# A change to a kernel

A Trainium2 kernel in Tile for eight cores. Each change is traced through the code before it is run; then its result is given, and at the end why.

## The inputs

From the reference program:

~~~python
kernel_name = 'mk_seq_postln_d1_jaxref_r8_38e36b'
~~~

The reference program's inputs, by name, type and shape, before any split over the cores:

~~~text
L0_attn_x: bfloat16 [32, 256, 128]
L0_attn_in_proj_w: bfloat16 [512, 128]
L0_attn_in_proj_b: bfloat16 [512]
L0_attn_conv_w: bfloat16 [256, 1, 4]
L0_attn_conv_b: bfloat16 [256]
L0_attn_A_log: bfloat16 [256, 16]
L0_attn_B_param: bfloat16 [256, 16]
L0_attn_C_param: bfloat16 [256, 16]
L0_attn_log_dt: bfloat16 [256]
L0_attn_out_proj_w: bfloat16 [128, 256]
L0_attn_out_proj_b: bfloat16 [128]
L0_ffn_shared_w1: bfloat16 [256, 128]
L0_ffn_shared_w2: bfloat16 [128, 256]
L0_ffn_expert_w1: bfloat16 [8, 256, 128]
L0_ffn_expert_w2: bfloat16 [8, 128, 256]
L0_ffn_router_w: bfloat16 [8, 128]
L0_ffn_ln_gamma: bfloat16 [128]
L0_ffn_ln_beta: bfloat16 [128]
~~~

## The kernel

This version passes the check below. Parts that the changes do not touch are left out, as marked.

~~~python
import concourse.bass as bass
from concourse import mybir
from concourse.masks import make_identity
BF = mybir.dt.bfloat16
F32 = mybir.dt.float32
ALU = mybir.AluOpType
ACTF = mybir.ActivationFunctionType
AX = mybir.AxisListType.X
PSUM = bass.MemoryType.PSUM
SHARD = ("core_a", "core_b", "hbm")
EPS = 1e-5
def input_shard_spec():
    return {
        "L0_attn_x": (SHARD, None, None),
        "L0_attn_A_log": (SHARD, None),
        "L0_attn_B_param": (SHARD, None),
        "L0_attn_C_param": (SHARD, None),
        "L0_attn_log_dt": (SHARD,),
        "L0_ffn_expert_w1": (SHARD, None, None),
        "L0_ffn_expert_w2": (SHARD, None, None),
    }
def kernel(tc, ins, outs):
    nc = tc.nc
# ... lines 24 to 32 stand in the diff
def _body(tc, nc, ins, out, cp, wk, psz, psa, psm):
    A = {k.replace("L0_attn_", "").replace("L0_ffn_", ""): v for k, v in ins.items()}
    kscr = nc.dram_tensor("kscr", [32, 320], BF)
    def sb(shape, dt, name):
        return cp.tile(shape, dt, name=name)
    EWall = sb([128, 8, 4, 128], BF, "EWall")
    U = [sb([128, 1024], BF, f"U{c}") for c in range(2)]
    Yr = [sb([128, 4, 256], BF, f"Yr{i}") for i in range(2)]
    OUTg = [sb([128, 8, 2, 128], BF, f"OUTg{b}") for b in range(4)]
    kpar = sb([4, 4, 128], BF, "kpar")
    ldt = sb([4, 8], BF, "ldt")
    xs = sb([128, 4, 2, 128], BF, "xs")
    wx = sb([128, 2, 2, 128], BF, "wx")
    cw = sb([128, 2, 4], BF, "cw")
    cb = sb([128, 2], BF, "cb")
    ib = sb([128, 2], BF, "ib")
    ibr = sb([1, 256], BF, "ibr")
    gb = sb([128, 2], BF, "gb")
    wq = sb([128, 2, 4, 128], BF, "wq")
    opw = sb([128, 256], BF, "opw")
    rw = sb([8, 128], BF, "rw")
    bo = sb([128, 128], BF, "bo")
    ipw = A["in_proj_w"]
    warm = sb([128, 512], BF, "warm")
    ident = sb([128, 128], BF, "ident")
    tau = sb([128, 256], F32, "tau")
    xT = sb([128, 4, 259], BF, "xT")
    ones1 = sb([1, 1], BF, "ones1")
    kmask = sb([128, 4, 32], BF, "kmask")
    kpad = sb([32, 320], BF, "kpad")
    onesm = sb([128, 128], BF, "onesm")
# ... lines 64 to 97 stand in the diff
            nc.scalar.activation(hT[:, 256:512], ph[:, 2:4].rearrange("p t k -> p (t k)"), ACTF.Identity,
                                 bias=gbf[:, 1:2], scale=gbf[:, 0:1])
        else:
# ... lines 101 to 196 stand in the diff
        nc.scalar.dma_start(out=ldt[:], in_=A["log_dt"].rearrange("(g c) -> g c", g=4))
        make_identity(nc, ident[:])
        nc.sync.dma_start(out=kpar[:, 0, :], in_=A["A_log"].rearrange("(g c) n -> g (c n)", g=4))
        nc.scalar.dma_start(out=cw[:].rearrange("p c t -> p (c t)"),
                            in_=A["conv_w"].rearrange("(p c) o t -> p (c o t)", c=2))
        nc.gpsimd.iota(tau[:], [[1, 256]], base=0, channel_multiplier=0, allow_small_or_imprecise_dtypes=True)
        nc.gpsimd.memset(xT[:, :, 0:3], 0.0)
        cctx = tc.collective(replica_groups=[list(range(8))], sems=5,
                             shared_outs=[EWall[:], U[0][:], U[1][:], Yr[0][:], Yr[1][:]])
        with cctx as cc:
            nc.sync.dma_start(out=wx[:, 0].rearrange("p c k -> p (c k)"),
                              in_=ipw[0:256, :].rearrange("(p c) k -> p (c k)", c=2))
            nc.sync.dma_start(out=kpar[:, 1, :], in_=A["B_param"].rearrange("(g c) n -> g (c n)", g=4))
            nc.sync.dma_start(out=kpar[:, 2, :], in_=A["C_param"].rearrange("(g c) n -> g (c n)", g=4))
            nc.gpsimd.dma_start(out=ib[:], in_=A["in_proj_b"][0:256].rearrange("(p c) -> p c", c=2))
            nc.gpsimd.dma_start(out=cb[:], in_=A["conv_b"].rearrange("(p c) -> p c", c=2))
            diag = sb([128, 2, 4, 128], BF, "diag")
            for ct in range(2):
                nc.gpsimd.tensor_tensor(diag[:, ct], ident[:].unsqueeze(1).broadcast_to([128, 4, 128]),
                                        cw[:, ct, :].unsqueeze(2).broadcast_to([128, 4, 128]), ALU.mult)
            nc.gpsimd.memset(kmask[:], 1.0)
            nc.gpsimd.affine_select(out=kmask[:], in_=kmask[:], pattern=[[128, 4], [-16, 32]], base=0,
                                    channel_multiplier=1, compare_op=ALU.is_ge, fill=0.0)
            nc.gpsimd.affine_select(out=kmask[:], in_=kmask[:], pattern=[[-128, 4], [16, 32]], base=15,
                                    channel_multiplier=-1, compare_op=ALU.is_ge, fill=0.0)
            nc.gpsimd.dma_start(out=ibr[:], in_=A["in_proj_b"][256:512].rearrange("(o d) -> o d", o=1))
            nc.gpsimd.memset(ones1[:], 1.0)
            nc.gpsimd.memset(kpad[:, 0:64], 0.0)
            nc.gpsimd.memset(onesm[:], 1.0 / 128)
            nc.gpsimd.memset(mhalf[:], -0.5)
            opb = sb([128, 8, 4, 8], BF, "opb")
            ibp = sb([1, 8, 4, 8], BF, "ibp")
            nc.sync.dma_start(out=wx[:, 1], in_=ipw[256:512, :].rearrange("(c p) k -> p c k", c=2))
            for o, (n1, n2) in enumerate((("expert_w1", "expert_w2"), ("shared_w1", "shared_w2"))):
                w1 = A[n1]
                w2 = A[n2]
                if o == 0:
                    w1 = w1.rearrange("e f d -> (e f) d")
                    w2 = w2.rearrange("e f d -> (e f) d")
                nc.sync.dma_start(out=wq[:, o, 0:2, :], in_=w1.rearrange("(h p) d -> p h d", h=2))
                nc.sync.dma_start(out=wq[:, o, 2:4, :].rearrange("p h d -> p (h d)"), in_=w2[:, :])
                if o == 0:
# ... lines 239 to 245 stand in the diff
            warmup(5)
            nc.vector.tensor_copy(kpar[:, 3, :].rearrange("g (c n) -> g c n", n=16),
                                  ldt[:].unsqueeze(2).broadcast_to([4, 8, 16]))
            kp2 = psm.tile([128, 4, 4], BF, name="kp2", tag="m")
            for i in (0, 3):
                nc.tensor.transpose(kp2[:, i, :], kpar[:, i, :], ident[0:4, 0:4])
            rate = sb([128, 4], F32, "rate")
            edt = sb([128, 4], F32, "edt")
            wgt = sb([128, 4], F32, "wgt")
            kps = sb([128, 4, 4], F32, "kps")
            nc.vector.tensor_copy(kps[:, 0::3, :], kp2[:, 0::3, :])
            nc.vector.tensor_tensor(rate[:], kps[:, 0, :], kps[:, 3, :], ALU.add)
            nc.scalar.activation(edt[:], kps[:, 3, :], ACTF.Exp)
            nc.scalar.activation(rate[:], rate[:], ACTF.Exp)
            kE = sb([128, 4, 256], BF, "kE")
            for g in range(4):
                nc.scalar.activation(kE[:, g, :], tau[:], ACTF.Exp, scale=rate[:, g:g + 1])
            WT = sb([128, 2, 4, 128], BF, "WT")
            W2T = sb([128, 8, 4, 8], BF, "W2T")
            def wtap(ct):
                pw = psm.tile([128, 4, 128], F32, name="pw", tag="m")
                nc.tensor.matmul(pw[:], wx[:, 0, ct, :], diag[:, ct], start=True, stop=True)
                if ct == 0:
                    nc.vector.tensor_copy(WT[:, ct], pw[:])
                else:
                    nc.scalar.copy(WT[:, ct], pw[:])
            for bp in range(2):
                px = psz.tile([128, 2, 2, 128], BF, name="px", tag="z")
                for b in range(2):
                    for tt in range(2):
                        nc.tensor.transpose(px[:, b, tt, :], xs[:, 2 * bp + b, tt, :], ident[:])
                nc.vector.tensor_copy(xT[:, 2 * bp:2 * bp + 2, 3:259].rearrange("k b (p t) -> k b p t", t=2),
                                      px[:].rearrange("k b t p -> k b p t"))
            klhs = sb([128, 4, 32], BF, "klhs")
            kp3 = psm.tile([128, 2, 4], BF, name="kp3", tag="m")
            for i in (1, 2):
                nc.tensor.transpose(kp3[:, i - 1, :], kpar[:, i, :], ident[0:4, 0:4])
            nc.vector.tensor_tensor(wgt[:], edt[:], kp3[:, 0, :], ALU.mult)
            warmup(1)
            wtap(0)
            nc.vector.tensor_tensor(wgt[:], wgt[:], kp3[:, 1, :], ALU.mult)
            nc.vector.tensor_tensor(klhs[:], kmask[:], wgt[:].unsqueeze(2).broadcast_to([128, 4, 32]), ALU.mult)
            warmup(1)
            wtap(1)
            cwf = sb([128, 2, 4], F32, "cwf")
            bu = sb([128, 2], F32, "bu")
            pc = sb([128, 2, 3], F32, "pc")
            cws = sb([128, 2], F32, "cws")
            nc.vector.tensor_tensor(cwf[:], cw[:], ib[:].unsqueeze(2).broadcast_to([128, 2, 4]), ALU.mult)
            nc.vector.tensor_copy(pc[:, :, 2:3], cwf[:, :, 0:1])
            nc.vector.tensor_reduce(cws[:], cwf[:], AX, ALU.add)
            nc.vector.tensor_tensor(pc[:, :, 1:2], pc[:, :, 2:3], cwf[:, :, 1:2], ALU.add)
            nc.vector.tensor_tensor(bu[:], cws[:], cb[:], ALU.add)
            nc.vector.tensor_tensor(pc[:, :, 0:1], pc[:, :, 1:2], cwf[:, :, 2:3], ALU.add)
            sc = sb([128, 2, 3], F32, "sc")
            hs = sb([128, 2, 3], F32, "hs")
            nhs = sb([128, 2, 3], F32, "nhs")
            EW = sb([128, 2, 4, 128], BF, "EW")
            qa = [sb([128, 4, 128], BF, f"qa{o}") for o in range(2)]
            qb = [sb([128, 4, 128], BF, f"qb{o}") for o in range(2)]
            def quant1(o):
                nc.vector.tensor_reduce(sc[:, o, 0:2], wq[:, o, 0:2, :], AX, ALU.add, apply_absolute_value=True)
                nc.vector.tensor_reduce(sc[:, o, 2:3], wq[:, o, 2:4, :].rearrange("p h d -> p (h d)"), AX, ALU.add,
                                        apply_absolute_value=True)
            def quant2(o):
                nc.vector.tensor_scalar(sc[:, o, 0:2], sc[:, o, 0:2], 1.0 / 128, EPS, ALU.mult, ALU.max)
                nc.vector.tensor_scalar(sc[:, o, 2:3], sc[:, o, 2:3], 1.0 / 256, EPS, ALU.mult, ALU.max)
                nc.vector.tensor_scalar(hs[:, o], sc[:, o], 0.5, None, ALU.mult)
                nc.vector.tensor_scalar(nhs[:, o], sc[:, o], -0.5, None, ALU.mult)
            def quant3(o, j):
                lo, hi = ((0, 1), (1, 2), (2, 4))[j]
                nc.vector.tensor_scalar(qa[o][:, lo:hi, :], wq[:, o, lo:hi, :], hs[:, o, j:j + 1], sc[:, o, j:j + 1],
                                        ALU.is_gt, ALU.mult)
                nc.vector.tensor_scalar(qb[o][:, lo:hi, :], wq[:, o, lo:hi, :], nhs[:, o, j:j + 1], sc[:, o, j:j + 1],
                                        ALU.is_lt, ALU.mult)
            def quant4(o):
                nc.vector.tensor_tensor(qa[o][:], qa[o][:], qb[o][:], ALU.subtract)
            def quant_t(o):
                pe = psm.tile([128, 4, 128], BF, name="pe", tag="m")
                for j in range(4):
                    nc.tensor.transpose(pe[:, j, :], qa[o][:, j, :], ident[:])
                nc.vector.tensor_copy(EW[:, o], pe[:])
            u = [sb([128, 4, 256], BF, f"u{c}") for c in range(2)]
            T = [sb([128, 8, 256], BF, f"T{q}") for q in range(2)]
            def loadT(eng, q, h):
                eng.dma_start(out=T[q][64 * h:64 * h + 64], in_=bass.AP(kscr[:, :].tensor, 1 + (16 * h + 8 * q) * 320,
                                                                        [[1, 64], [320, 8], [1, 256]]))
            def upart(ct, bp):
                pu = psz.tile([128, 2, 256], F32, name="pu", tag="z")
# ... lines 335 to 337 left out
                nc.vector.tensor_tensor(pu[:, :, 0:3], pu[:, :, 0:3], pc[:, ct, :].unsqueeze(1).broadcast_to([128, 2, 3]),
                                        ALU.subtract)
                nc.scalar.activation(u[ct][:, bp * 2:bp * 2 + 2, ::-1], pu[:], ACTF.Silu, bias=bu[:, ct:ct + 1])
            def usend(ct):
                return cc.remote_dma_broadcast_einops(
                    U[ct][:], u[ct][:].rearrange("p b t -> p (b t)"),
                    remote_sem=cc.sems[ct], rearrange="R (S a) f -> S (R a) f", sizes={"a": 16})
            upart(0, 0)
            kps2 = psm.tile([32, 256], F32, name="kps2", tag="m")
# ... lines 347 to 354 left out
            quant3(0, 0)
            upart(1, 0)
            quant3(0, 1)
            quant3(0, 2)
            upart(1, 1)
            uinc.append(usend(1))
            nc.sync.dma_start(out=rw[:], in_=A["router_w"][:, :])
            nc.sync.dma_start(out=bo[:], in_=A["out_proj_b"].rearrange("(o d) -> o d", o=1).broadcast_to([128, 128]))
# ... lines 363 to 367 left out
            pw2 = psm.tile([128, 2, 128], BF, name="pw2", tag="m")
            for ct in range(2):
                nc.tensor.transpose(pw2[:, ct, :], wx[:, 1, ct, :], ident[:])
            nc.vector.tensor_copy(W2T[:].rearrange("k i j r -> k r i j"),
                                  pw2[:].rearrange("k c (r i j) -> k (c r) i j", r=4, i=8))
            nc.gpsimd.iota(vidx[:], [[0, 4], [-1, 8]], base=8, channel_multiplier=0, allow_small_or_imprecise_dtypes=True)
            ibp4 = sb([1, 8, 4, 32], BF, "ibp4")
            nc.vector.tensor_copy(ibp4[:], ibp[:].rearrange("o i j r -> o i (j r)").unsqueeze(2).broadcast_to([1, 8, 4, 32]))
            pb2 = psm.tile([128, 8], F32, name="pb2", tag="m")
            for i in range(8):
                nc.tensor.matmul(pb2[:, i:i + 1], ibp4[:, i].rearrange("o b q -> o (b q)"), ones1[:], start=True, stop=True)
            b2 = sb([128, 8], F32, "b2")
            nc.vector.tensor_copy(b2[:], pb2[:])
            quant4(0)
            quant_t(0)
            gate2 = [sb([128, 2, 2, 256], BF, f"gate2{i}") for i in range(2)]
            def gates(q, h):
                pg = psz.tile([128, 2, 256], F32, name="pg", tag="z")
                for ii in range(2):
                    i = 4 * h + 2 * q + ii
                    for b in range(4):
                        nc.tensor.matmul(pg[32 * b:32 * b + 32, ii, :], W2T[:, i].rearrange("k j r -> k (j r)"),
                                         xT[:, b, 3:259], start=True, stop=True, tile_position=(0, 32 * b))
                for ii in range(2):
                    i = 4 * h + 2 * q + ii
                    nc.scalar.activation(gate2[q][:, h, ii], pg[:, ii], ACTF.Silu, bias=b2[:, i:i + 1])
            opb4 = sb([128, 8, 4, 32], BF, "opb4")
            nc.vector.tensor_copy(opb4[:], opb[:].rearrange("o i j r -> o i (j r)").unsqueeze(2).broadcast_to([128, 8, 4, 32]))
            UT = [sb([128, 4, 8, 4, 8], BF, f"UT{c}") for c in range(2)]
            idh = ident[:].rearrange("p (r h a) -> p h r a", r=8, h=2)
            idm = sb([128, 2, 64], BF, "idm")
            nc.vector.tensor_copy(idm[:].rearrange("p h (r a) -> p h r a", r=8), idh)
            cen = sb([128, 128], BF, "cen")
            nc.vector.tensor_tensor(cen[:], ident[:], onesm[:], ALU.subtract)
            def utrans(ct, kk):
                pt = psz.tile([128, 2, 4, 64], F32, name="pt", tag="z")
                for k2 in range(2):
                    k = 2 * kk + k2
                    for b in range(4):
                        s0 = b * 256 + (3 - k) * 64
                        for h in range(2):
                            nc.tensor.matmul(pt[64 * h:64 * h + 64, k2, b, :], U[ct][:, s0:s0 + 64], idm[:, h],
                                             start=True, stop=True, tile_position=(0, 64 * h))
                dst = UT[ct][:, 2 * kk:2 * kk + 2].rearrange("s k a b r -> s k b r a")
                src = pt[:].rearrange("s k b (r a) -> s k b r a", r=8)
                for k2 in range(2):
                    if kk == 0 or ct == 0:
                        nc.vector.tensor_copy(dst[:, k2], src[:, k2])
                    else:
                        nc.scalar.copy(dst[:, k2], src[:, k2])
            opT = sb([128, 8, 128], BF, "opT")
            def opw_t(h):
                po = psm.tile([128, 4, 128], F32, name="po", tag="m")
                for i in range(4):
                    nc.tensor.matmul(po[:, i, :], opb4[:, 4 * h + i].rearrange("o b q -> o (b q)"), cen[:], start=True,
                                     stop=True)
                nc.scalar.copy(opT[:, 4 * h:4 * h + 4], po[:])
            gates(0, 0)
            gates(0, 1)
            cc.wait_inc(cc.sems[0], uinc[0], acquire=[U[0][:]])
            utrans(0, 0)
            utrans(0, 1)
            gates(1, 0)
            gates(1, 1)
            quant1(1)
            quant2(1)
            cc.wait_inc(cc.sems[1], uinc[1], acquire=[U[1][:]])
            utrans(1, 0)
            utrans(1, 1)
            opw_t(0)
            opw_t(1)
            po2 = psm.tile([128, 8], BF, name="po2", tag="m")
            nc.tensor.transpose(po2[:], rw[:], ident[0:8, 0:8])
            rwT = sb([128, 8], BF, "rwT")
            nc.vector.tensor_copy(rwT[:], po2[:])
            bom = sb([128, 1], F32, "bom")
            nc.vector.tensor_reduce(bom[:], bo[:], AX, ALU.add)
            nc.vector.tensor_scalar(bom[:], bom[:], 1.0 / 128, None, ALU.mult)
            bo4 = sb([128, 2, 128], BF, "bo4")
            nc.vector.tensor_scalar(bo4[:], bo[:].unsqueeze(1).broadcast_to([128, 2, 128]), bom[:, 0:1], None, ALU.subtract)
# ... lines 448 to 454 stand in the diff
                pY = [psz.tile([128, 2, 256], F32, name="pY", tag="z") for _ in range(2)]
                for ii in range(2):
                    for k in range(4):
                        for j in range(4):
                            for h in range(2):
                                ap = 2 * (2 * q + ii) + j // 2
                                nc.tensor.matmul(
                                    pY[h][32 * j:32 * j + 32, ii, 64 * k:256],
                                    UT[j % 2][64 * h:64 * h + 64, k, ap].rearrange("s b r -> s (b r)"),
                                    T[q][64 * h:64 * h + 64, 4 * ii + j, 0:256 - 64 * k],
                                    start=(k == 0), stop=(k == 3), tile_position=(64 * h, 32 * j))
                nc.vector.tensor_copy(Ys[q][:, 0], pY[0][:])
                nc.scalar.copy(Ys[q][:, 1], pY[1][:])
                yinc.append(cc.remote_dma_broadcast_einops(
                    Yr[q][:].rearrange("p i t -> p (i t)"), Ys[q][:].rearrange("p h i t -> p (h i t)"),
                    remote_sem=cc.sems[2 + q], rearrange="R (j b S) f -> S (b j R) f", sizes={"j": 4, "b": 4}))
            einc = cc.remote_dma_broadcast_einops(
                EWall[:].rearrange("p r j k -> p r (j k)"), EW[:, 0].rearrange("p j k -> p (j k)"),
                remote_sem=cc.sems[4], repeat="R p f -> S p R f")
            prv = [psz.tile([128, 256], F32, name="pr", tag="z") for b in range(4)]
            for b in range(4):
                nc.tensor.matmul(prv[b][:], onesm[:], bo4[:].rearrange("o t d -> o (t d)"), start=True, stop=False)
# ... lines 477 to 482 stand in the diff
            for q in range(2):
                cc.wait_inc(cc.sems[2 + q], yinc[q], acquire=[Yr[q][:]])
                g = wk.tile([128, 4, 256], BF, name="g", tag="g")
                nc.vector.tensor_tensor(g[:], Yr[q][:], gate2[q][:].rearrange("p h i t -> p (h i) t"), ALU.mult)
                for h in range(2):
                    for ii in range(2):
                        for tt in range(2):
                            for b in range(4):
                                nc.tensor.matmul(prv[b][:, tt * 128:tt * 128 + 128], g[32 * b:32 * b + 32, 2 * h + ii, tt::2],
                                                 opT[32 * b:32 * b + 32, 4 * h + 2 * q + ii, :], start=False,
# ... lines 493 to 528 stand in the diff
                    nc.tensor.matmul(pz[:, f, :], W[:, f, :], rhs[:], start=True, stop=True)
                nc.scalar.activation(se[:], pz[:], ACTF.Silu)
            else:
                for f in range(2):
                    pz = psz.tile([128, N], F32, name="pz", tag="z")
                    nc.tensor.matmul(pz[:], W[:, f, :], rhs[:], start=True, stop=True)
                    nc.scalar.activation(se[:, f, :], pz[:], ACTF.Silu)
            st8[k, "se"] = se
        def w2(k):
# ... lines 538 to 581 stand in the diff
~~~

## The check

Each version is built for the chip and then run in the instruction-level simulator with its race detector on. The run must end, and the outputs must be finite and agree with the reference within bounds. A version can fail by a data race, a semaphore race, a deadlock, NaN or inf, wrong values, a read of memory that it has not written, or a refusal by the build. The simulator fills memory that was never written with NaN and refuses most reads of bytes that still belong to an earlier tile. Tile gives a tile its slot at its first write; tiles of one tag take their slots in the order in which the code first writes them, while other ready work may be reordered; a deadlock over slots is found when the kernel is built.

## Change 1, to the kernel above

~~~diff
--- before.py
+++ after.py
@@ -24,9 +24,10 @@
     with (
         tc.sbuf_pool(name="cst", bufs=1) as cp,
         tc.sbuf_pool(name="wk", bufs=2) as wk,
-        tc.tile_pool(name="psz", bufs=4, space=PSUM) as psz,
+        tc.tile_pool(name="psz", bufs=3, space=PSUM) as psz,
         tc.tile_pool(name="psa", bufs=2, space=PSUM) as psa,
         tc.tile_pool(name="psm", bufs=2, space=PSUM) as psm,
+        tc.manual_schedule(),
         nc.allow_non_contiguous_dma(reason="small parameter vectors, toeplitz reads"),
     ):
         _body(tc, nc, ins, outs[0], cp, wk, psz, psa, psm)
@@ -64,34 +65,46 @@
     mhalf = sb([128, 8], F32, "mhalf")
     vidx = sb([128, 4, 8], F32, "vidx")
     chunks = [(0, 2), (2, 1), (3, 1)]
-    hc = sb([128, 4, 2, 128], BF, "hc")
+    hc = sb([128, 8, 128], BF, "hc")
     C = [dict() for _ in chunks]
-    mv = [wk.tile([128, 2, 2], F32, name="mv", tag=f"mv{b}", bufs=1) for b in range(4)]
-    s = [wk.tile([128, 2], F32, name="s", tag=f"s{b}", bufs=1) for b in range(4)]
-    s1 = [wk.tile([128, 2], F32, name="s1", tag=f"s1{b}", bufs=1) for b in range(4)]
+    halves = [dict(), dict()]
+    for hd in halves:
+        for nm in ("mv", "va", "ve", "s", "s1"):
+            hd[nm] = sb([128, 4, 2] if nm == "mv" else [128, 4], F32, f"{nm}{id(hd) == id(halves[1])}")
     def stats(b):
+        hd = halves[b // 2]
         st = wk.tile([128, 2, 6], F32, name="st", tag="st")
-        va = wk.tile([128, 2], F32, name="va", tag="va")
         for t in range(2):
-            nc.vector.bn_stats(st[:, t, :], hc[:, b, t, :])
+            nc.vector.bn_stats(st[:, t, :], hc[:, 2 * b + t, :])
         for t in range(2):
-            nc.vector.bn_aggr(mv[b][:, t, :], st[:, t, :])
-        nc.vector.tensor_scalar(va[:], mv[b][:, :, 1], 1.0 + EPS, EPS * EPS, ALU.mult, ALU.add)
-        nc.gpsimd.tensor_tensor(s[b][:], va[:], mhalf[:, 0:2], ALU.pow)
-    def ln1(c):
+            nc.vector.bn_aggr(hd["mv"][:, 2 * (b % 2) + t, :], st[:, t, :])
+        if b % 2:
+            nc.vector.tensor_scalar(hd["va"][:], hd["mv"][:, :, 1], 1.0 + EPS, EPS * EPS, ALU.mult, ALU.add)
+            nc.gpsimd.tensor_tensor(hd["s"][:], hd["va"][:], mhalf[:, 0:4], ALU.pow)
+    def s1pow(h):
+        hd = halves[h]
+        nc.gpsimd.tensor_scalar(hd["ve"][:], hd["mv"][:, :, 1], EPS, None, ALU.add)
+        nc.gpsimd.tensor_tensor(hd["s1"][:], hd["ve"][:], mhalf[:, 0:4], ALU.pow)
+    def tiles(c):
         b0, nb = chunks[c]
-        n = 2 * nb
-        d = C[c]
-        ph = psm.tile([128, n, 128], F32, name="ph", tag="m")
-        for t in range(n):
-            b = b0 + t // 2
+        return range(2 * b0, 2 * b0 + 2 * nb)
+    def ln1_mm(c):
+        d = C[c]
+        n = len(tiles(c))
+        d["ph"] = psm.tile([128, n, 128], F32, name="ph", tag="m")
+        for i, t in enumerate(tiles(c)):
             dg = wk.tile([128, 128], BF, name="dg", tag="dg", bufs=4)
-            if c == 0 and t % 2:
-                nc.scalar.mul(dg[:], ident[:], s[b][:, t % 2:t % 2 + 1])
+            sc_ = halves[t // 4]["s"][:, t % 4:t % 4 + 1]
+            if c == 0 and i % 2:
+                nc.scalar.mul(dg[:], ident[:], sc_)
             else:
-                nc.vector.tensor_scalar(dg[:], ident[:], s[b][:, t % 2:t % 2 + 1], None, ALU.mult)
-            nc.tensor.matmul(ph[:, t, :], hc[:, b, t % 2, :], dg[:], start=True, stop=True)
-        hT = wk.tile([128, n * 128], BF, name="hT", tag=f"hT{c}", bufs=1)
+                nc.vector.tensor_scalar(dg[:], ident[:], sc_, None, ALU.mult)
+            nc.tensor.matmul(d["ph"][:, i, :], hc[:, t, :], dg[:], start=True, stop=True)
+    def ln1_hT(c):
+        d = C[c]
+        n = len(tiles(c))
+        ph = d["ph"]
+        hT = sb([128, n * 128], BF, f"hT{c}")
         if c == 0:
             nc.vector.tensor_scalar(hT[:, 0:256], ph[:, 0:2].rearrange("p t k -> p (t k)"), gbf[:, 0:1], gbf[:, 1:2],
                                     ALU.mult, ALU.add)
@@ -101,96 +114,115 @@
             nc.vector.tensor_scalar(hT[:], ph[:].rearrange("p t k -> p (t k)"), gbf[:, 0:1], gbf[:, 1:2],
                                     ALU.mult, ALU.add)
         d["hT"] = hT
-    def resid(c):
-        b0, nb = chunks[c]
-        d = C[c]
-        d["dx"] = []
-        with tc.issue_after(d["anchor"].ins):
-            for b in range(b0, b0 + nb):
-                ve = wk.tile([128, 2], F32, name="ve", tag="ve")
-                nc.gpsimd.tensor_scalar(ve[:], mv[b][:, :, 1], EPS, None, ALU.add)
-                nc.gpsimd.tensor_tensor(s1[b][:], ve[:], mhalf[:, 0:2], ALU.pow)
-                for t in range(2):
-                    dx = wk.tile([128, 128], BF, name="dx", tag="dx", bufs=4)
-                    nc.gpsimd.tensor_scalar(dx[:], ident[:], s1[b][:, t:t + 1], None, ALU.mult)
-                    d["dx"].append(dx)
-    def router1(c):
-        d = C[c]
-        n = 2 * chunks[c][1]
-        pl = psm.tile([128, n, 8], F32, name="pl", tag="m")
+    def logits(c):
+        d = C[c]
+        n = len(tiles(c))
+        d["pl"] = psm.tile([128, n, 8], F32, name="pl", tag="m")
         for t in range(n):
-            nc.tensor.matmul(pl[:, t, :], d["hT"][:, t * 128:(t + 1) * 128], rwT[:], start=True, stop=True)
-        lm = wk.tile([128, n], F32, name="lm", tag=f"lm{c}", bufs=1)
-        dl = wk.tile([128, n, 8], F32, name="dl", tag=f"dl{c}", bufs=1)
-        vv = wk.tile([128, n, 8], F32, name="vv", tag=f"vv{c}", bufs=1)
-        v = wk.tile([128, n], BF, name="v", tag=f"v{c}", bufs=1)
-        nc.vector.tensor_reduce(lm[:], pl[:], AX, ALU.max)
-        nc.vector.tensor_tensor(dl[:], pl[:], lm[:].unsqueeze(2).broadcast_to([128, n, 8]), ALU.subtract)
+            nc.tensor.matmul(d["pl"][:, t, :], d["hT"][:, t * 128:(t + 1) * 128], rwT[:], start=True, stop=True)
+    def route(c):
+        d = C[c]
+        n = len(tiles(c))
+        lm = sb([128, n], F32, f"lm{c}")
+        dl = sb([128, n, 8], F32, f"dl{c}")
+        vv = sb([128, n, 8], F32, f"vv{c}")
+        d["v"] = sb([128, n], BF, f"v{c}")
+        nc.vector.tensor_reduce(lm[:], d["pl"][:], AX, ALU.max)
+        nc.vector.tensor_tensor(dl[:], d["pl"][:], lm[:].unsqueeze(2).broadcast_to([128, n, 8]), ALU.subtract)
         nc.vector.scalar_tensor_tensor(vv[:], dl[:], 0.0, vidx[:, 0:n], ALU.is_ge, ALU.mult)
-        d["anchor"] = nc.vector.tensor_reduce(v[:], vv[:], AX, ALU.max)
-        d["v"], d["dl"] = v, dl
-        pv = psm.tile([128, n * 128], F32, name="pv", tag="m")
+        nc.vector.tensor_reduce(d["v"][:], vv[:], AX, ALU.max)
+        d["dl"] = dl
+    def spread_mm(c):
+        d = C[c]
+        n = len(tiles(c))
+        d["pv"] = psm.tile([128, n * 128], F32, name="pv", tag="m")
         for t in range(n):
-            nc.tensor.matmul(pv[:, t * 128:(t + 1) * 128], d["v"][:, t:t + 1].broadcast_to([128, 128]), ident[:],
+            nc.tensor.matmul(d["pv"][:, t * 128:(t + 1) * 128], d["v"][:, t:t + 1].broadcast_to([128, 128]), ident[:],
                              start=True, stop=True)
-        vb = wk.tile([128, n * 128], BF, name="vb", tag=f"vb{c}", bufs=1)
-        nc.vector.tensor_copy(vb[:], pv[:])
-        d["vb"] = vb
-    def gate(c):
-        d = C[c]
-        n = 2 * chunks[c][1]
-        th = wk.tile([128, n, 8], F32, name="th", tag=f"th{c}", bufs=1)
-        den = wk.tile([128, n, 8], F32, name="den", tag=f"den{c}", bufs=1)
-        gs = wk.tile([128, n], F32, name="gs", tag=f"gs{c}", bufs=1)
+    def spread(c):
+        d = C[c]
+        n = len(tiles(c))
+        d["vb"] = sb([128, n * 128], BF, f"vb{c}")
+        nc.vector.tensor_copy(d["vb"][:], d["pv"][:])
+    def gate_a(c):
+        d = C[c]
+        n = len(tiles(c))
+        th = d["th"] = sb([128, n, 8], F32, f"th{c}")
+        den = d["den"] = sb([128, n, 8], F32, f"den{c}")
         nc.scalar.activation(th[:], d["dl"][:], ACTF.Tanh, scale=-0.5)
         nc.gpsimd.tensor_scalar(den[:], th[:], 1.0, None, ALU.add)
-        nc.vector.reciprocal(den[:], den[:])
         nc.gpsimd.tensor_scalar(th[:], th[:], -1.0, 1.0, ALU.mult, ALU.add)
-        nc.gpsimd.tensor_tensor(th[:], th[:], den[:], ALU.mult)
-        nc.vector.tensor_reduce(gs[:], th[:], AX, ALU.add)
-        nc.vector.reciprocal(gs[:], gs[:])
-        d["gate"] = gs
-    def shared_out(c):
-        d = C[c]
-        n = 2 * chunks[c][1]
-        sx = wk.tile([128, n, 128], F32, name="sx", tag=f"sx{c}", bufs=1)
-        nc.scalar.copy(sx[:], d["pS"][:])
-        d["sx"] = sx
-    def final(c):
-        d = C[c]
-        n = 2 * chunks[c][1]
-        pR = d["pR"]
-        st2 = wk.tile([128, n, 6], F32, name="st2", tag=f"st2{c}", bufs=1)
-        mv2 = wk.tile([128, n, 2], F32, name="mv2", tag=f"mv2{c}", bufs=1)
-        rs = wk.tile([128, n], F32, name="rs", tag=f"rs{c}", bufs=1)
-        zf = wk.tile([128, n, 128], F32, name="zf", tag=f"zf{c}", bufs=1)
-        OUT = wk.tile([128, n, 128], BF, name="OUT", tag=f"OUT{c}", bufs=1)
+    def gate_b(c):
+        d = C[c]
+        nc.vector.reciprocal(d["den"][:], d["den"][:])
+        nc.gpsimd.tensor_tensor(d["th"][:], d["th"][:], d["den"][:], ALU.mult)
+    def gate_c(c):
+        d = C[c]
+        n = len(tiles(c))
+        gs = d["gs"] = sb([128, n], F32, f"gs{c}")
+        ge = d["ge"] = sb([128, n], F32, f"ge{c}")
+        nc.vector.tensor_reduce(gs[:], d["th"][:], AX, ALU.add)
+        nc.gpsimd.tensor_tensor(ge[:], gs[:], gs[:], ALU.mult)
+        nc.gpsimd.tensor_scalar(ge[:], ge[:], EPS, None, ALU.mult)
+    def resid(c):
+        d = C[c]
+        d["dx"] = []
+        for t in tiles(c):
+            dx = wk.tile([128, 128], BF, name="dx", tag="dx", bufs=4)
+            nc.gpsimd.tensor_scalar(dx[:], ident[:], halves[t // 4]["s1"][:, t % 4:t % 4 + 1], None, ALU.mult)
+            d["dx"].append(dx)
+    def resid_mm(c):
+        d = C[c]
+        n = len(tiles(c))
+        for i, t in enumerate(tiles(c)):
+            nc.tensor.matmul(d["pS"][:, i, :], d["dx"][i][:], hc[:, t, :], start=False, stop=(i == n - 1))
+    def mix(c):
+        d = C[c]
+        n = len(tiles(c))
+        d["sx"] = sb([128, n, 128], BF, f"sx{c}")
         for t in range(n):
-            nc.vector.scalar_tensor_tensor(zf[:, t, :], pR[:, t, :], d["gate"][:, t:t + 1], d["sx"][:, t, :],
-                                           ALU.mult, ALU.add)
+            nc.scalar.mul(d["sx"][:, t, :], d["pS"][:, t, :], d["gs"][:, t:t + 1])
+    def mix_mm(c):
+        d = C[c]
+        nc.tensor.matmul(d["pR"][:].rearrange("p t k -> p (t k)"), ident[:],
+                         d["sx"][:].rearrange("p t k -> p (t k)"), start=False, stop=False)
+    def final_a(c):
+        d = C[c]
+        n = len(tiles(c))
+        st2 = sb([128, n, 6], F32, f"st2{c}")
+        mv2 = d["mv2"] = sb([128, n, 2], F32, f"mv2{c}")
+        rs = d["rs"] = sb([128, n], F32, f"rs{c}")
         for t in range(n):
-            nc.vector.bn_stats(st2[:, t, :], zf[:, t, :])
+            nc.vector.bn_stats(st2[:, t, :], d["pR"][:, t, :])
         for t in range(n):
             nc.vector.bn_aggr(mv2[:, t, :], st2[:, t, :])
-        nc.vector.tensor_scalar(rs[:], mv2[:, :, 1], EPS, None, ALU.add)
+        nc.vector.tensor_tensor(rs[:], mv2[:, :, 1], d["ge"][:], ALU.add)
         nc.gpsimd.tensor_tensor(rs[:], rs[:], mhalf[:, 0:n], ALU.pow)
-        for t in range(n):
-            nc.vector.tensor_scalar(OUT[:, t, :], zf[:, t, :], mv2[:, t, 0:1], rs[:, t:t + 1],
-                                    ALU.subtract, ALU.mult)
-        return OUT
-    def send(c, OUT):
-        b0, nb = chunks[c]
-        for i in range(nb):
-            b = b0 + i
-            sem = co.sems[b]
-            inc = co.remote_dma_broadcast_einops(
-                OUTg[b][:].rearrange("p r t d -> p r (t d)"),
-                OUT[:, 2 * i:2 * i + 2].rearrange("p t d -> p (t d)"),
-                remote_sem=sem, repeat="R p f -> S p R f")
-            co.wait_inc(sem, inc, acquire=[OUTg[b][:]])
-            nc.sync.dma_start(out=out.rearrange("(r b) (p t) d -> b p r (t d)", b=4, t=2)[b],
-                              in_=OUTg[b][:].rearrange("p r t d -> p r (t d)"))
-    with tc.manual_schedule():
+    def final_b(c, ts, eng):
+        d = C[c]
+        n = len(tiles(c))
+        if "OUT" not in d:
+            d["OUT"] = sb([128, n, 128], BF, f"OUT{c}")
+            d["nm"] = sb([128, n], F32, f"nm{c}")
+        if eng == "act":
+            nc.vector.scalar_tensor_tensor(d["nm"][:], d["mv2"][:, :, 0], -1.0, d["rs"][:], ALU.mult, ALU.mult)
+        for t in ts:
+            if eng == "act":
+                nc.scalar.activation(d["OUT"][:, t, :], d["pR"][:, t, :], ACTF.Identity, bias=d["nm"][:, t:t + 1],
+                                     scale=d["rs"][:, t:t + 1])
+            else:
+                nc.vector.tensor_scalar(d["OUT"][:, t, :], d["pR"][:, t, :], d["mv2"][:, t, 0:1], d["rs"][:, t:t + 1],
+                                        ALU.subtract, ALU.mult)
+    def send(c, i):
+        b = chunks[c][0] + i
+        inc = co.remote_dma_broadcast_einops(
+            OUTg[b][:].rearrange("p r t d -> p r (t d)"),
+            C[c]["OUT"][:, 2 * i:2 * i + 2].rearrange("p t d -> p (t d)"),
+            remote_sem=co.sems[b], repeat="R p f -> S p R f")
+        co.wait_inc(co.sems[b], inc, acquire=[OUTg[b][:]])
+        nc.sync.dma_start(out=out.rearrange("(r b) (p t) d -> b p r (t d)", b=4, t=2)[b],
+                          in_=OUTg[b][:].rearrange("p r t d -> p r (t d)"))
+    if True:
         nc.vector.memset(warm[:], 0.0)
         nc.sync.dma_start(out=xs[:].rearrange("p b t d -> p b (t d)"),
                           in_=A["x"].rearrange("b (p t) d -> p b (t d)", t=2))
@@ -239,7 +271,7 @@
                     nc.sync.dma_start(out=opw[:], in_=A["out_proj_w"][:, :])
             nc.gpsimd.tensor_copy(ibp[:], ibr[:].rearrange("o (r i j) -> o i j r", r=8, i=8))
             nc.gpsimd.tensor_copy(opb[:], opw[:].rearrange("o (r i j) -> o i j r", r=8, i=8))
-            pwm = psa.tile([128, 512], F32, name="pwm", tag="r")
+            pwm = psa.tile([128, 512], F32, name="pwm", tag="r", bufs=2)
             def warmup(n):
                 for _ in range(n):
                     nc.tensor.matmul(pwm[:], warm[:, 0:128], warm[:], start=True, stop=True)
@@ -448,7 +480,6 @@
             gbf = sb([128, 2], F32, "gbf")
             nc.vector.tensor_copy(gbf[:], gb[:])
             quant3(1, 0)
-            quant3(1, 1)
             Ys = [sb([128, 2, 2, 256], BF, f"Ys{i}") for i in range(2)]
             yinc = []
             for q in range(2):
@@ -477,6 +508,7 @@
                 for tt in range(2):
                     nc.tensor.matmul(prv[b][:, tt * 128:tt * 128 + 128], xT[:, b, 3 + tt::2], cen[:], start=False,
                                      stop=False)
+            quant3(1, 1)
             quant3(1, 2)
             quant4(1)
             warmup(3)
@@ -493,36 +525,52 @@
                                                  stop=(q == 1 and h == 1 and ii == 1 and tt == 1), tile_position=(32 * b, 0))
             cc.wait_inc(cc.sems[4], einc, acquire=[EWall[:]])
             for b in range(4):
-                nc.scalar.copy(hc[:, b].rearrange("p t d -> p (t d)"), prv[b][:])
-                if b < 2:
-                    stats(b)
-            ln1(0)
-            quant_t(1)
-            router1(0)
+                nc.scalar.copy(hc[:, 2 * b:2 * b + 2].rearrange("p t d -> p (t d)"), prv[b][:])
+                stats(b)
     with tc.collective(replica_groups=[list(range(8))], sems=4, shared_outs=[o[:] for o in OUTg]) as co:
+        steps = [(c, e) for c in range(3) for e in (8, 0, 1, 2, 3, 4, 5, 6, 7)]
+        fill = {
+            0: [lambda: route(0), lambda: s1pow(0), lambda: resid(0), lambda: spread_mm(0), lambda: spread(0)],
+            1: [lambda: gate_a(0), lambda: ln1_mm(1)],
+            2: [lambda: ln1_hT(1), lambda: logits(1)],
+            3: [lambda: gate_b(0), lambda: route(1), lambda: spread_mm(1), lambda: s1pow(1)],
+            4: [lambda: spread(1), lambda: ln1_mm(2), lambda: gate_a(1)],
+            5: [lambda: gate_c(0), lambda: resid_mm(0), lambda: ln1_hT(2), lambda: logits(2), lambda: resid(1)],
+            6: [lambda: mix(0), lambda: route(2), lambda: spread_mm(2), lambda: gate_b(1)],
+            7: [lambda: mix_mm(0), lambda: spread(2), lambda: gate_a(2)],
+            8: [lambda: gate_c(1), lambda: resid(2)],
+            10: [lambda: final_a(0), lambda: gate_b(2)],
+            12: [lambda: resid_mm(1), lambda: final_b(0, (1, 3), "act"), lambda: final_b(0, (0,), "dve")],
+            13: [lambda: final_b(0, (2,), "dve"), lambda: send(0, 0), lambda: send(0, 1), lambda: mix(1)],
+            14: [lambda: mix_mm(1), lambda: gate_c(2)],
+            19: [lambda: final_a(1)],
+            21: [lambda: final_b(1, (1,), "act"), lambda: final_b(1, (0,), "dve"), lambda: send(1, 0), lambda: resid_mm(2)],
+            22: [lambda: mix(2)],
+            23: [lambda: mix_mm(2)],
+        }
         st8 = {}
-        def masked(k):
-            if k >= len(steps):
+        def mask(k):
+            if k >= len(steps) or steps[k][1] == 8:
                 return
             c, e = steps[k]
-            if e == 8:
+            n = len(tiles(c))
+            M = st8[k, "M"] = wk.tile([128, n * 128], BF, name="M", tag=f"M{n}", bufs=4)
+            nc.vector.tensor_scalar(M[:], C[c]["vb"][:], float(8 - e), None, ALU.is_equal)
+        def masked(k):
+            if k >= len(steps) or steps[k][1] == 8:
                 return
-            n = 2 * chunks[c][1]
-            d = C[c]
-            M = wk.tile([128, n * 128], BF, name="M", tag=f"M{n}", bufs=4)
-            hm = wk.tile([128, n * 128], BF, name="hm", tag=f"hm{n}", bufs=3)
-            (nc.gpsimd if c == 1 and e % 2 else nc.vector).tensor_scalar(M[:], d["vb"][:], float(8 - e), None,
-                                                                         ALU.is_equal)
-            nc.vector.tensor_tensor(hm[:], d["hT"][:], M[:], ALU.mult)
-            st8[k, "hm"] = hm
+            c, e = steps[k]
+            n = len(tiles(c))
+            hm = st8[k, "hm"] = wk.tile([128, n * 128], BF, name="hm", tag=f"hm{n}", bufs=3)
+            nc.vector.tensor_tensor(hm[:], C[c]["hT"][:], st8[k, "M"][:], ALU.mult)
         def w1(k):
             c, e = steps[k]
-            n = 2 * chunks[c][1]
+            n = len(tiles(c))
             N = n * 128
             d = C[c]
             W = EW[:, 1] if e == 8 else EWall[:, e]
             rhs = d["hT"] if e == 8 else st8[k, "hm"]
-            se = wk.tile([128, 2, N], BF, name="se", tag=f"se{n}", bufs=2)
+            se = wk.tile([128, 2, N], BF, name="se", tag=f"se{n}", bufs=3)
             if n == 2:
                 pz = psz.tile([128, 2, N], F32, name="pz", tag="z")
                 for f in range(2):
@@ -538,44 +586,37 @@
             if k < 0:
                 return
             c, e = steps[k]
-            b0, nb = chunks[c]
-            n = 2 * nb
+            n = len(tiles(c))
             d = C[c]
             W = EW[:, 1] if e == 8 else EWall[:, e]
             se = st8[k, "se"]
             if e == 8:
-                acc = d["pS"] = psm.tile([128, n, 128], F32, name="pS", tag="m")
-                for t in range(n):
-                    nc.tensor.matmul(acc[:, t, :], d["dx"][t][:], hc[:, b0 + t // 2, t % 2, :], start=(t == 0), stop=False)
+                d["pS"] = psa.tile([128, n, 128], F32, name="pS", tag="s", bufs=1)
             elif e == 0:
-                acc = d["pR"] = psa.tile([128, n, 128], F32, name="pR", tag="r")
-            else:
-                acc = d["pR"]
+                d["pR"] = psa.tile([128, n, 128], F32, name="pR", tag="r", bufs=2)
+            acc = d["pS"] if e == 8 else d["pR"]
             for t in range(n):
                 for f in range(2):
                     nc.tensor.matmul(acc[:, t, :], se[:, f, t * 128:(t + 1) * 128], W[:, 2 + f, :],
-                                     start=(e == 0 and t == 0 and f == 0),
-                                     stop=(e in (7, 8) and t == n - 1 and f == 1))
-        steps = [(c, e) for c in range(3) for e in (8, 0, 1, 2, 3, 4, 5, 6, 7)]
-        fill = {
-            1: [lambda: shared_out(0), lambda: ln1(1), lambda: stats(3)],
-            2: [lambda: router1(1), lambda: resid(1)],
-            4: [lambda: gate(0)],
-            5: [lambda: ln1(2)],
-            6: [lambda: router1(2), lambda: resid(2)],
-            9: [lambda: send(0, final(0))],
-            10: [lambda: shared_out(1)],
-            12: [lambda: gate(1), lambda: gate(2)],
-            18: [lambda: send(1, final(1))],
-            19: [lambda: shared_out(2)],
-        }
-        resid(0)
-        stats(2)
+                                     start=(e in (0, 8) and t == 0 and f == 0),
+                                     stop=(e == 7 and t == n - 1 and f == 1))
+        ln1_mm(0)
+        ln1_hT(0)
+        quant_t(1)
+        logits(0)
         for k in range(len(steps)):
             w1(k)
             w2(k - 1)
-            masked(k + 1)
+            if k:
+                masked(k + 1)
             for f in fill.get(k, ()):
                 f()
+            if k == 0:
+                mask(1)
+                masked(1)
+            mask(k + 2)
         w2(len(steps) - 1)
-        send(2, final(2))
+        final_a(2)
+        final_b(2, (1,), "act")
+        final_b(2, (0,), "dve")
+        send(2, 0)
~~~

### Trace

1. The diff, hunk by hunk.
 - Pools: `psz` goes from `bufs=4` to `bufs=3`, and `tc.manual_schedule()` moves up to enclose `_body`.
 - Helpers: `hc` is reshaped to `[128, 8, 128]`. Statistics are kept per half in `halves`. `ln1`, `router1`, `gate`, `resid` and `final` are split. Many tiles move from `wk` to `sb`. `mix` and `mix_mm` put the shared output and residual into `pR` through PE. `if True:` replaces the old `with`.
 - `pwm` gets `bufs=2` under tag "r".
 - `quant3(1, 1)` moves below the `prv` opening matmuls.
 - The tail of the first collective copies `prv[b]` into `hc` and calls `stats(b)` for all four b.
 - The second collective gets a new `fill`, with `mask` split from `masked` and `se` at `bufs=3`.
 - `w2`: `pS` moves to `psa` tag "s" with `bufs=1`, and `pR` stays on tag "r". The driver loop is new.

2. PSUM banks. There are 8 banks per partition, and each PSUM tile here is padded to one bank. Before: psz 4, psa tag r 2, psm 2, which is 8. After: psz 3, psa r 2 plus s 1, psm 2, which is 8. Nothing overflows, and the third `psz` slot count is the price of tag "s".

3. Are three "z" slots enough for every group of "z" tiles alive together?
 - `px`, `pu`, `pg`, `pt` and `pz` are each written and then read by a copy or activation before much else. One is needed at a time, more only for overlap.
 - `pY = [psz.tile(...) for _ in range(2)]` needs two live tiles. Both are copied out by `nc.vector.tensor_copy(Ys[q][:, 0], pY[0][:])` and `nc.scalar.copy(Ys[q][:, 1], pY[1][:])` before the next q needs more. Three slots suffice.
 - `prv = [psz.tile([128, 256], F32, name="pr", tag="z") for b in range(4)]` makes four. This line is not in the diff, so it still makes four tiles of tag "z".

4. Tracing `prv` by hand. First writes come from `for b in range(4): nc.tensor.matmul(prv[b][:], onesm[:], bo4..., start=True, stop=False)`.
 - b=0, 1 and 2 take the three slots, once the last `pY` tiles are released by their copies into `Ys[1]`.
 - b=3 needs a fourth slot. All three belong to `prv[0]`, `prv[1]` and `prv[2]`, so it waits for one of them to be released, which depends on that tile's last accessor.

5. When is `prv[0]` last accessed? After the opening matmul come the `xT[:, b, 3 + tt::2]` by `cen` matmuls, `start=False`. Next come the q loop's matmuls from `g` into `prv[b][:, tt * 128:tt * 128 + 128]`, for q=0 and q=1. The last reader is `nc.scalar.copy(hc[:, 2 * b:2 * b + 2]..., prv[b][:])` at b=0. Release of `prv[0]` therefore follows that copy, which follows the q=1, h=1, ii=1, tt=1 matmul with b=0.

6. Could PE reach that matmul while the b=3 opening waits? The body is under `tc.manual_schedule()`, and PE's matmuls start and complete in program order by the Trainium skill's page on TensorE. The opening for b=3 stands ahead of all q-loop matmuls in the code. So `prv[3]` waits for the release of `prv[0]`, whose accessors lie behind the `prv[3]` opening on the same engine.
 If the order were free instead, could the `prv[0]` chain run first? Its q-loop matmuls depend only on `g`, `opT` and its own slot, so data alone would allow it. But the scheduling is manual here, and even before the change the body had it. The wait is a closed cycle: slot of `prv[0]`, copy, later matmuls, opening of `prv[3]`, slot.

7. Does sharing a slot rescue this? `[128, 256]` F32 is 1 KiB, half a bank, but each tile is padded to a bank and each tag slot holds one tile. No second tile fits a slot. The old `bufs=4` was exactly the count this list needs.

8. Other places. SBUF: `hT{c}`, `vb{c}`, `sx{c}` and `OUT{c}` were single-buffered in `wk` already. `sx` shrinks to BF, and the removed `zf` frees more. `se` grows by one slot: n=4 gives 2*512*2 = 2048 bytes, n=2 gives 1024. Growth is small.

9. `pS` with one slot: chunk 0 is opened at k=1 (`w2(0)`, e=8), receives `resid_mm(0)` at k=5 and is read by `mix(0)` at k=6. Chunk 1 opens at k=10. No trap there.
 `pR`: `pwm` holds one "r" slot, `pR(0)` the other at k=2. `pR(1)` at k=11 follows the last warmup. `pR(2)` at k=20 follows `final_b(0)` at k=12 and 13. These close.

10. `dx` with four slots: `resid(0)` fills four at k=0, `resid_mm(0)` reads them at k=5 ahead of `resid(1)` in the same list, and `resid(2)` at k=8 takes the other two. `resid_mm(1)` at k=12 and `resid_mm(2)` at k=21 read their own.
 `s1pow(0)` precedes `resid(0)`, and `s1pow(1)` at k=3 precedes k=5.

11. Mask order: at k=0 `route(0)`, `spread_mm(0)` and `spread(0)` write `vb0` before `mask(1)`, `masked(1)` and `mask(2)`. At k=8, `mask(10)` reads `vb1`, written at k=4. At k=17, `mask(19)` reads `vb2`, written at k=7. All are written first.
 `pR` mean and variance: `ge` = EPS·gs² is written in `gate_c(0)` at k=5 before `final_a(0)` at k=10. GpSimd touches only SBUF tiles in the new code.

12. Two "m" slots at the driver's start: `ph` is read by `ln1_hT(0)` before `pe` and `pl` need both, and each has its reader next. No cycle there.

13. Weighing: the only fault found is the slot cycle of tag "z" on the four `prv` tiles. It holds on every schedule that keeps PE in code order, and is met when the kernel is built, before any numeric result. The forecast is a deadlock over PSUM slots found by the build.

Verdict before the run: it deadlocks (chance of passing: 3 in 100).

### Result

The version deadlocked.

~~~text
concourse.bass_interp.DeadlockException: Deadlock detected!
Tile pr_658 (needed by I-668, InstMatmult from kernel.py::507) is waiting for a slot of tag 'z' of pool 'psz' (bufs=3); all of that tag's slots are held by pr_655, pr_656, pr_657.
If the tiles on a line above must be live at the same time, raise bufs= for their tag or give some of them another tag.
Core 0, ins I-669, InstMatmult from kernel.py::509 deadlocked waiting for instruction I-668, InstMatmult from kernel.py::507 to start in instruction I-669
Core 0, ins I-670, InstMatmult from kernel.py::509 deadlocked waiting for instruction I-668, InstMatmult from kernel.py::507 to start in instruction I-670
Core 0, ins I-670, InstMatmult from kernel.py::509 deadlocked waiting for instruction I-669, InstMatmult from kernel.py::509 to start in instruction I-670
Core 0, ins I-676, InstMatmult from kernel.py::277 deadlocked waiting for instruction I-670, InstMatmult from kernel.py::509 to start in instruction I-676
Core 0, ins I-677, InstMatmult from kernel.py::277 deadlocked waiting for instruction I-676, InstMatmult from kernel.py::277 to start in instruction I-677
Core 0, ins I-678, InstMatmult from kernel.py::277 deadlocked waiting for instruction I-677, InstMatmult from kernel.py::277 to start in instruction I-678
Core 0, ins I-682, InstMatmult from kernel.py::523 deadlocked waiting for instruction I-678, InstMatmult from kernel.py::277 to start in instruction I-682
Core 0, ins I-683, InstMatmult from kernel.py::523 deadlocked waiting for instruction I-682, InstMatmult from kernel.py::523 to start in instruction I-683
Core 0, ins I-684, InstMatmult from kernel.py::523 deadlocked waiting for instruction I-683, InstMatmult from kernel.py::523 to start in instruction I-684
Core 0, ins I-685, InstMatmult from kernel.py::523 deadlocked waiting for instruction I-670, InstMatmult from kernels/tile_own_7
~~~

## Trying a fix

Steps 4 to 6 already found this fault: `pr_658`, needed by I-668 at line 507, is `prv[3]`; `pr_655`, `pr_656` and `pr_657` are the first three, filling `psz` at `bufs=3`. The idle `psa` tag "s" can hold the fourth without a ninth bank.

~~~diff
--- before.py
+++ after.py
@@ -503,5 +503,6 @@
                 EWall[:].rearrange("p r j k -> p r (j k)"), EW[:, 0].rearrange("p j k -> p (j k)"),
                 remote_sem=cc.sems[4], repeat="R p f -> S p R f")
-            prv = [psz.tile([128, 256], F32, name="pr", tag="z") for b in range(4)]
+            prv = [psz.tile([128, 256], F32, name="pr", tag="z") for b in range(3)]
+            prv.append(psa.tile([128, 256], F32, name="pr3", tag="s", bufs=1))
             for b in range(4):
                 nc.tensor.matmul(prv[b][:], onesm[:], bo4[:].rearrange("o t d -> o (t d)"), start=True, stop=False)
~~~

Three `prv` tiles fit tag "z", and the fourth takes tag "s". Its last reader, the copy into `hc`, stands before `w2(0)` first writes `pS`, so that slot closes no cycle. PSUM stays at 3 + 2 + 1 + 2 = 8 banks. The remaining risk is a fault in the new driver loop that the deadlock hid, such as an order of `fill` or the BF rounding of `sx`; the printed orders all close. Chance of passing: 87 in 100.

The patched version passed the check.

The run confirms that the deadlock is gone and that no second fault stood behind it for the check; the patched version was not run on a chip. The patch cures the fault for the check. It gives up no part of the change: `psz` stays at `bufs=3`. The first `pS` now shares a bank with the fourth `prv` tile, so it cannot be written before that tile's copy into `hc`. The printed code shows no other place to mend.

## Why change 1 failed

The deciding rule is that a tag slot holds one tile until that tile's last accessor, so tiles opened together, and released only behind later work on the same engine, need a slot each where that engine's order is fixed. The message states the slot part; `tc.manual_schedule()` supplies the fixed order. Before the change, `bufs=4` covered the unchanged list of four `prv` tiles.

On a chip. The build stops while the instructions are being ordered, so no program exists and nothing reaches a chip.

The trace in hindsight. Steps 4 to 6 decided it and hold. Step 11 is loosely worded: in "at k=0 `route(0)`, `spread_mm(0)` and `spread(0)` write `vb0`", only `spread(0)` writes it, and the other two prepare `v0` and `pv` for it. The order it gives holds. Step 6 raised a free order and dismissed it because the schedule is manual; the message, in which later matmuls wait for the fourth opening, agrees. Step 9's count for `pS` fits the patched version, whose passing run shows that sharing that bank with an earlier tile builds and runs.

To carry over. When a change lowers `bufs` of a pool under a manual schedule, look in the unchanged lines for lists of tiles of that tag that are opened together and released only after later work on the same engine.
